# Bidirectional gated state-space mixer followed by a routed mixture-of-experts layer

A Trainium2 kernel in raw Bass, and a series of changes to it. Each change is traced through the code, then its result is given.

Each pass of `Fori(0, B)` handles one sequence in phases that Pool, the scalar engine, PE and the vector engine close together through `phase_end` and s_phase. In the scan phase, 8 steps of 512 tokens pass through a four-tap convolution: `tap0` on the scalar engine starts acc, `taps` on the vector engine finishes the x channels, and `taps_bc` on Pool finishes the B/C channels before the tanh gates. The 32 chunks of 128 tokens then go through `prepare` and `scan` on PE, with `tokens_major` and `decays` on the scalar engine and `mix` and `carry` on the vector engine, in buffers and PSUM banks that alternate with `q % 2`. The state st keeps each head in its own diagonal block, so one matmul of cs with st serves both heads. In this phase semaphores with absolute counts, computed from b, the step and the chunk, order the exchanges between engines.

## The inputs

The reference program's inputs, by name, type and shape:

~~~text
L0_attn_u: float32 [2, 2048, 128]
L0_attn_in_proj_w: float32 [642, 128]
L0_attn_conv_w: float32 [384, 4]
L0_attn_conv_b: float32 [384]
L0_attn_conv_w_bw: float32 [384, 4]
L0_attn_conv_b_bw: float32 [384]
L0_attn_dt_bias: float32 [2]
L0_attn_dt_bias_bw: float32 [2]
L0_attn_A_log: float32 [2]
L0_attn_A_b_log: float32 [2]
L0_attn_D: float32 [2]
L0_attn_D_b: float32 [2]
L0_attn_norm_w: float32 [256]
L0_attn_out_proj_w: float32 [128, 256]
L0_ffn_gate_w: float32 [8, 128]
L0_ffn_gate_b: float32 [8]
L0_ffn_expert_bias: float32 [8]
L0_ffn_w1: float32 [8, 128, 512]
L0_ffn_b1: float32 [8, 512]
L0_ffn_w2: float32 [8, 512, 128]
L0_ffn_b2: float32 [8, 128]
L0_c: float32 [2, 128]
L0_wmod: float32 [128, 768]
~~~

## The kernel

This version passes the check below. Parts that the changes do not touch are left out, as marked.

~~~python
from contextlib import ExitStack
import numpy as np
import concourse.bass as bass
from concourse import mybir
F32 = mybir.dt.float32
BF16 = mybir.dt.bfloat16
ALU = mybir.AluOpType
ACT = mybir.ActivationFunctionType
AX_X = mybir.AxisListType.X
P = 128
B, L, DM = 2, 2048, 128
NH, HD, NS = 2, 128, 64
DI = NH * HD
KC = 4
HALO = KC - 1
NE, FF = 8, 512
EPS = 1e-5
TPB = L // P
BT = 4
BLK = BT * P
NBLK = TPB // BT
NG = 3
STEPS = 2 * NBLK
CHUNKS = STEPS * BT
NDT = NH
ZW = DI + NDT
FC = FF // P
MASKED = -30000.0
NTOK = B * L
REGION = NTOK + P
NSLOT = NTOK // P + NE - 1
ROW = 2 * DM + 4
def step_of(s):
    return (1, NBLK - 1 - s) if s < NBLK else (0, s - NBLK)
def chunk_of(q):
    return (1, TPB - 1 - q) if q < TPB else (0, q - TPB)
def build(nc, u, w_xbc, w_zdt, conv_w, conv_b, dt_bias, a_log, d_skip, norm_w, w_out, gate_w, gate_b,
          w1, b1, w2, b2, c_t, wmod, out):
    ctx = ExitStack()
    with ctx:
        def sb(name, shape, dt=F32):
            return ctx.enter_context(nc.sbuf_tensor(name, shape, dt))
        def sem(name):
            return ctx.enter_context(nc.semaphore(name))
        bank = [ctx.enter_context(nc.psum_tensor(f"bank{i}", [P, 512], F32)) for i in range(8)]
# ... lines 46 to 78 left out
        ARENA = sb("arena", [P, 2 * TPB * DI + NG * (L + 2 * HALO)])
        yz = ARENA[:, 0:2 * TPB * DI].rearrange("p (d t c) -> p d t c", d=2, t=TPB)
        raw = ARENA[:, 2 * TPB * DI:].rearrange("p (g c) -> p g c", g=NG)
        wm = ARENA[:, 0:6 * DM]
        wo = ARENA[:, 6 * DM:8 * DM].rearrange("p (h c) -> p h c", h=NH)
        gtmp = ARENA[:, 8 * DM:12 * DM].rearrange("p (b k c) -> p b k c", b=B, k=2)
        erow = ARENA[0:3 * NH * TPB, 12 * DM:12 * DM + 5 * P].rearrange("p (k c) -> p k c", k=5)
        xn = ARENA[:, 20 * DM:24 * DM].rearrange("p (k c) -> p k c", k=4)
        sp = ARENA[:, 24 * DM:24 * DM + 8 * 2 * NH * TPB].rearrange("p (k c) -> p k c", k=8)
        e0rep = ARENA[:, 32 * DM:32 * DM + 2 * 3 * NH * TPB].rearrange("p (d c k) -> p d c k", d=2, c=3)
        zs = sb("zs", [P, TPB, DI])
        stat = sb("stat", [P, TPB, 6])
        mv = sb("mv", [P, TPB, 2])
        ve = sb("ve", [P, TPB])
        rstd = sb("rstd", [P, TPB])
        mhalf = sb("mhalf", [P, 2 * TPB])
        dtr = sb("dtr", [P, TPB, NDT])
        NQ = 2 * NH * TPB
        biasb = sb("biasb", [P, 2 * NH, TPB])
        ab = sb("ab", [P, 2 * NH, TPB])
        dtv = sb("dtv", [P, NQ])
        av = sb("av", [P, NQ])
        etab = sb("etab", [P, 2, NQ])
        wB = sb("wB", [P, NQ])
        ssq = sb("ssq", [P, 2, TPB])
        rn = sb("rn", [P, 2, TPB])
        rt = sb("rt", [P, 2, TPB])
        hT = sb("hT", [P, 2, BLK])
        acc = sb("acc", [P, NG, BLK])
        cx = sb("cx", [P, 2, NH, BLK])
        bc = sb("bc", [P, 2, BLK])
        cc = sb("cc", [P, 2, BLK])
        cs = sb("cs", [P, 2, P])
        lseg = sb("lseg", [P, 2, NH, P])
        xt = sb("xt", [P, 2, DI])
        bs = sb("bs", [P, 2, NH, NH, NS])
        es = sb("es", [P, 2, NH, P])
        ms = sb("ms", [P, 2, NH, P])
        st = sb("st", [P, 2, DI])
        etot = sb("etot", [P, 2, TPB])
        eparts = sb("eparts", [3 * NH * TPB, 2, P], BF16)
        esplit = sb("esplit", [3 * NH * TPB, 3, P], BF16)
        pick = sb("pick", [3 * NH * TPB, TPB, P], BF16)
        ws = sb("ws", [P, 2, DI])
        vs = sb("vs", [P, 2, DI])
        junk = sb("junk", [P, DI])
        prod = sb("prod", [P, BLK])
        y1 = cx[:, 0].rearrange("p g c -> p (g c)").rearrange("p (j c) -> p j c", j=BT)
        ysum = cx[:, 1].rearrange("p g c -> p (g c)").rearrange("p (j c) -> p j c", j=BT)
        yT = acc[:, 0:2].rearrange("p g c -> p (g c)").rearrange("p (j c) -> p j c", j=BT)
        o1 = acc[:, 2].rearrange("p (j c) -> p j c", j=BT)
        xn2 = es[:, :].rearrange("p a h c -> p (a h) c")
        h2c = ms[:, :].rearrange("p a h c -> p (a h) c")
# ... lines 132 to 164 left out
        s_spe = sem("s_spe")
        s_a = sem("s_a")
        s_pfx = sem("s_pfx")
        s_etab = sem("s_etab")
        s_wB = sem("s_wB")
        s_tap0 = sem("s_tap0")
        s_tap = sem("s_tap")
        s_tapb = sem("s_tapb")
        s_prod = sem("s_prod")
        s_th = sem("s_th")
        s_gx1 = sem("s_gx1")
        s_gx = sem("s_gx")
        s_bc = sem("s_bc")
        s_cc = sem("s_cc")
        s_sn = sem("s_sn")
        s_rep = sem("s_rep")
        s_erow = sem("s_erow")
# ... lines 182 to 184 left out
        s_sg = sem("s_sg")
        s_ys = sem("s_ys")
        s_xt = sem("s_xt")
        s_e = sem("s_e")
        s_m = sem("s_m")
        s_S = sem("s_S")
        s_v = sem("s_v")
        s_yz = sem("s_yz")
# ... lines 193 to 241 left out
        def over(n):
            at[0] += n
            return ARENA[:, at[0] - n:at[0]]
        NM = NTOK // P
# ... lines 246 to 257 left out
        XR = ROW - DM
# ... lines 259 to 269 left out
        routed = nc.dram_tensor("routed_rows", (NE * REGION + P, ROW), F32, kind="Internal").ap()
# ... lines 271 to 273 left out
        def hold(eng, signal, value):
            eng.wait_ge(signal, value)
            eng.sem_inc(s_held, 1)
        def phase_end(eng, b, n):
            eng.sem_inc(s_held, 1)
            eng.drain().then_inc(s_phase, 1)
            hold(eng, s_phase, b * 12 + 4 * (n + 1))
        def col(d, h, t):
            c = (d * NH + h) * TPB + t
            return slice(c, c + 1)
        out_rows = out.rearrange("b t d -> (b t) d")
        NR = 7 + BT
# ... lines 286 to 313 left out
            def load_rows(s, k):
                first = sp_.value_load(slot_r[0:1, 0, bass.ds(s, 1)], min_val=0, max_val=NE * REGION)
                sp_.dma_start(rh[:, k, :], routed[bass.ds(first, P), 0:DM]).then_inc(s_rb[k], 16)
                sp_.dma_start(xr[:, bass.ds(s, 1), :].rearrange("p a c -> p (a c)"),
                              routed[bass.ds(first, P), DM:ROW]).then_inc(s_rb[k], 16)
# ... lines 319 to 327 left out
        NLOAD = 13 * 16
        @block.gpsimd
        def _(pool):
            n = [0]
            def link(ins):
                n[0] += 1
                ins.then_inc(s_pool0, 1)
                hold(pool, s_pool0, n[0])
# ... lines 336 to 364 left out
            W = NH * TPB
            for c in range(3):
                pv = pick[c * W:(c + 1) * W, :, :].rearrange("k t (h n) -> k t h n", h=NH)
                link(pool.memset(pick[c * W:(c + 1) * W, :, :], 0.0))
                for h in range(NH):
                    link(pool.affine_select(out=pv[:, :, h, :], in_=pv[:, :, h, :], compare_op=ALU.not_equal, fill=1.0,
                                            base=-h * TPB, pattern=[[-1, TPB], [0, NS]], channel_multiplier=1))
            hold(pool, s_load, NLOAD)
            for k in range(2 * NH):
# ... lines 374 to 377 left out
            with pool.Fori(0, B) as b:
# ... lines 379 to 382 left out
                phase_end(pool, b, 0)
                def decay_rows(q):
                    d, t = chunk_of(q)
                    if q >= 2:
                        hold(pool, s_sg, b * CHUNKS + q - 1)
                    for h in range(NH):
                        last = pool.tensor_scalar(lseg[:, q % 2, h, :], strict[:, d, :],
                                                  av[:, col(d, h, t)], 1.0, ALU.mult, ALU.mult)
                    last.then_inc(s_L, 1)
                def taps_bc(s, k):
                    d, blk = step_of(s)
                    c0 = HALO + blk * BLK + (k - HALO) * (1 - 2 * d)
                    done = b * STEPS * HALO + HALO * s + HALO - 1 - k
                    hold(pool, s_tapb, done)
                    pool.tensor_scalar(prod[:, :], raw[:, NH, c0:c0 + BLK], cw[:, d, NH, k:k + 1], 1.0,
                                       ALU.mult, ALU.mult).then_inc(s_prod, 1)
                    if k == HALO - 1:
                        hold(pool, s_tap0, b * STEPS * NG + s * NG + NG)
                    hold(pool, s_prod, done + 1)
                    pool.tensor_tensor(acc[:, NH, :], acc[:, NH, :], prod[:, :], ALU.add).then_inc(s_tapb, 1)
                def gate_x(s):
                    for g in range(NH):
                        hold(pool, s_th, b * STEPS * NG + s * NG + g + 1)
                        pool.tensor_scalar(cx[:, s % 2, g, :], cx[:, s % 2, g, :], 1.0, 1.0,
                                           ALU.add, ALU.mult).then_inc(s_gx1, 1)
                    for g in range(NH):
                        hold(pool, s_gx1, b * STEPS * NH + s * NH + g + 1)
                        pool.tensor_tensor(cx[:, s % 2, g, :], cx[:, s % 2, g, :], acc[:, g, :],
                                           ALU.mult).then_inc(s_gx, 1)
                for k in (2, 1, 0):
                    taps_bc(0, k)
                gate_x(0)
                taps_bc(1, 2)
                decay_rows(0)
                decay_rows(1)
                for q in range(CHUNKS):
                    s, j = q // BT, q % BT
                    if q + 2 < CHUNKS:
                        decay_rows(q + 2)
                    if j < 2 and s + 1 < STEPS:
                        taps_bc(s + 1, 1 - j)
                    if j == 2 and s + 1 < STEPS:
                        gate_x(s + 1)
                    if j == 3 and s + 2 < STEPS:
                        taps_bc(s + 2, 2)
                phase_end(pool, b, 1)
                pool.tensor_scalar(rt[:, :, :], ssq[:, :, :], 1.0 / DI, EPS, ALU.mult, ALU.add).then_inc(s_rt, 1)
                hold(pool, s_rt, b + 1)
                pool.tensor_tensor(rn[:, :, :], rt[:, :, :], mhalf[:, :].rearrange("p (d t) -> p d t", d=2),
                                   ALU.pow).then_inc(s_rn, 1)
                def scatter(i):
                    hold(pool, s_pos, b * NBLK + i + 1)
                    hold(pool, s_x1r, b * NBLK + i + 1)
                    for j in range(BT):
                        k = (i % 2) * BT + j
                        pool.indirect_dma_start(routed[:, :], bass.IndirectOffsetOnAxis(ap=rowat[:, k, :].bitcast(mybir.dt.uint32), axis=0),
                                                rows[:, k, :], None).then_inc(s_scat[k], 16)
# ... lines 440 to 460 left out
            pool.iota(m128, pattern=[[P, NM]], base=0, channel_multiplier=0,
                      allow_small_or_imprecise_dtypes=True).then_inc(s_tab, 1)
            pool.iota(slot_i, pattern=[[1, NSLOT]], base=0, channel_multiplier=0,
                      allow_small_or_imprecise_dtypes=True).then_inc(s_tab, 1)
            hold(pool, s_padi, 1)
            for e in range(NE):
                pool.indirect_dma_start(routed[:, :], bass.IndirectOffsetOnAxis(ap=padi[:, e:e + 1].bitcast(mybir.dt.uint32), axis=0),
                                        padrow[:, :], None).then_inc(s_pad, 16)
            def token_numbers(s, k, rk, free16):
                hold(pool, s_rb[k], rk)
                if free16 is not None:
                    hold(pool, s_out[k], free16)
                pool.tensor_copy(tok[:, k, :], xr[:, bass.ds(s, 1), DM:DM + 1].rearrange("p a c -> p (a c)")).then_inc(s_tok, 1)
            def put(s, k):
                hold(pool, s_ob, s + 1)
                hold(pool, s_tok, s + 1)
                pool.indirect_dma_start(out_rows, bass.IndirectOffsetOnAxis(ap=tok[:, k, :].bitcast(mybir.dt.uint32), axis=0),
                                        ob[:, k, :], None, bounds_check=NTOK - 1, oob_is_err=False).then_inc(s_out[k], 16)
            for s in range(4):
                token_numbers(s, s, 32, None)
# ... lines 481 to 493 left out
        def _(act):
# ... lines 495 to 498 left out
            with act.Fori(0, B) as b:
                def modulate(i):
                    hold(act, s_xT, b * TPB + 4 * i + 4)
                    if i >= 2:
                        hold(act, s_zmm, b * TPB + 4 * (i - 1))
                    act.activation(hT[:, i % 2, :], bank[i % 2][:, :], ACT.Identity,
                                   bias=modc[:, 0, bass.ds(b, 1)], scale=modc[:, 1, bass.ds(b, 1)]).then_inc(s_hT, 1)
                modulate(0)
                for i in range(NBLK):
                    if i + 1 < NBLK:
                        modulate(i + 1)
                    for j in range(BT):
                        n, t = BT * i + j, BT * (NBLK - 1 - i) + j
                        pz = bank[5 + n % 3]
                        act.wait_ge(s_zmm, b * TPB + n + 1)
                        act.activation(zs[:, t, :], pz[:, 0:DI], ACT.Silu)
                        act.activation(dtr[:, t, :], pz[:, DI:ZW], ACT.Identity).then_inc(s_z, 1)
                act.wait_ge(s_spe, b * 4 + 1)
                act.activation(sp[:, 2, :], sp[:, 1, :], ACT.Exp, scale=-1.0).then_inc(s_spe, 1)
                act.wait_ge(s_spe, b * 4 + 3)
                act.activation(sp[:, 4, :], sp[:, 3, :], ACT.Ln).then_inc(s_spe, 1)
                act.wait_ge(s_pfx, b + 1)
                act.activation(etab[:, :, :], bank[5][:, 0:2 * NQ].rearrange("p (k c) -> p k c", k=2), ACT.Exp)
                act.activation(etot[:, :, :], bank[5][:, 2 * NQ:2 * NQ + 2 * TPB].rearrange("p (d t) -> p d t", d=2),
                               ACT.Exp).then_inc(s_etab, 1)
                phase_end(act, b, 0)
                def tap0(s):
                    d, k = step_of(s)
                    if s >= 1:
                        act.wait_ge(s_gx, b * STEPS * NH + NH * s)
                        act.wait_ge(s_bc, b * STEPS + s)
                    for g in range(NG):
                        act.activation(acc[:, g, :], raw[:, g, HALO + k * BLK:HALO + (k + 1) * BLK], ACT.Identity,
                                       bias=cb[:, d, g:g + 1], scale=cw[:, d, g, KC - 1:KC]).then_inc(s_tap0, 1)
                def tanhs(s):
                    if s >= 2:
                        act.wait_ge(s_sg, b * CHUNKS + BT * (s - 1))
                    act.wait_ge(s_tap, b * STEPS * 6 + 6 * (s + 1))
                    for g in range(NH):
                        act.activation(cx[:, s % 2, g, :], acc[:, g, :], ACT.Tanh).then_inc(s_th, 1)
                    act.wait_ge(s_tapb, b * STEPS * 3 + 3 * (s + 1))
                    act.activation(bc[:, s % 2, :], acc[:, NH, :], ACT.Tanh).then_inc(s_th, 1)
                def two_c(s):
                    act.wait_ge(s_bc, b * STEPS + s + 1)
                    if s >= 2:
                        act.wait_ge(s_m, b * CHUNKS + BT * (s - 1))
                    act.activation(cc[0:NS, s % 2, :], bc[NS:2 * NS, s % 2, :], ACT.Copy)
                    act.activation(cc[NS:2 * NS, s % 2, :], bc[NS:2 * NS, s % 2, :], ACT.Copy).then_inc(s_cc, 1)
                def tokens_major(q):
                    d, t = chunk_of(q)
                    tx = bank[q % 2]
                    act.wait_ge(s_tx, b * CHUNKS + q + 1)
                    if q >= 2:
                        act.wait_ge(s_ys, b * CHUNKS + q - 1)
                        act.wait_ge(s_v, b * CHUNKS + q - 1)
                    act.activation(xt[:, q % 2, :], tx[:, 0:DI], ACT.Copy)
                    for h in range(NH):
                        act.activation(bs[:, q % 2, h, h, :], tx[:, DI:DI + NS], ACT.Copy, scale=wB[:, col(d, h, t)])
                    for h in range(NH):
                        last = act.activation(ws[:, q % 2, h * HD:(h + 1) * HD], tx[:, h * HD:(h + 1) * HD], ACT.Copy,
                                              scale=dsk[:, d * NH + h:d * NH + h + 1])
                    last.then_inc(s_xt, 1)
                def decays(q):
                    act.wait_ge(s_sg, b * CHUNKS + q + 1)
                    if q >= 2:
                        act.wait_ge(s_m, b * CHUNKS + q - 1)
                    act.activation(es[:, q % 2, :, :], bank[2 + q % 2][:, 0:DI].rearrange("p (h i) -> p h i", h=NH),
                                   ACT.Exp).then_inc(s_e, 1)
                def squares(q):
                    d, t = chunk_of(q)
                    act.wait_ge(s_yz, b * CHUNKS + q + 1)
                    if q >= 1:
                        act.wait_ge(s_sq, b * CHUNKS + q)
                    act.activation(junk[:, :], yz[:, d, t, :], ACT.Square,
                                   accum_out=ssq[:, d, t:t + 1]).then_inc(s_sq, 1)
                tap0(0)
                tanhs(0)
                two_c(0)
                tap0(1)
                tokens_major(0)
                decays(0)
                for q in range(CHUNKS):
                    s, j = q // BT, q % BT
                    if q + 1 < CHUNKS:
                        tokens_major(q + 1)
                        decays(q + 1)
                    if q >= 2:
                        squares(q - 2)
                    if j == 1 and s + 1 < STEPS:
                        tanhs(s + 1)
                    if j == 2 and s + 1 < STEPS:
                        two_c(s + 1)
                        if s + 2 < STEPS:
                            tap0(s + 2)
                squares(CHUNKS - 2)
                squares(CHUNKS - 1)
                phase_end(act, b, 1)
                hold(act, s_rn, b + 1)
                def forward(i):
                    if i >= 1:
                        act.wait_ge(s_ysum, b * NBLK + i)
                    for j in range(BT):
                        t = BT * i + j
                        last = act.activation(y1[:, j, :], yz[:, 0, t, :], ACT.Copy, scale=rn[:, 0, t:t + 1])
                    last.then_inc(s_y1, 1)
                def out_T(i):
                    act.wait_ge(s_yTm, b * NBLK + i + 1)
                    if i >= 1:
                        act.wait_ge(s_o, b * NBLK + i)
                    for k in range(2):
                        last = act.activation(yT[:, 2 * k:2 * k + 2, :], bank[k][:, :].rearrange("p (j c) -> p j c", j=2),
                                              ACT.Copy)
                    last.then_inc(s_yT, 1)
                forward(0)
                forward(1)
                out_T(0)
                for i in range(NBLK):
# ... lines 616 to 621 left out
                    if i >= 1:
                        act.wait_ge(s_lgm, g)
                    act.activation(h2c, bank[4 + i % 2][:, :].rearrange("p (j c) -> p j c", j=BT), ACT.Copy).then_inc(s_h2c, 1)
                phase_end(act, b, 2)
            def rows_T(s, a, first):
                act.wait_ge(s_eT, s + 1)
                if not first:
                    act.wait_ge(s_h1, s - 1)
                act.activation(hTs[:, a, :], bank[a][:, 0:P], ACT.Copy).then_inc(s_eTc, 1)
            def rectify(s, a, first):
                act.wait_ge(s_hx, s + 1)
                if not first:
                    act.wait_ge(s_y2, s - 1)
                act.activation(hr[:, a, :], bank[4 + a][:, :], ACT.Relu).then_inc(s_hr, 1)
# ... lines 636 to 649 left out
        def _(pe):
# ... lines 651 to 660 left out
            with pe.Fori(0, B) as b:
                def turn(i):
                    for j in range(BT):
                        n = BT * i + j
                        pe.wait_ge(s_xn, b * TPB + n + 1)
                        if i >= 2 and j == 0:
                            pe.wait_ge(s_hT, b * NBLK + i - 1)
                        pe.transpose(bank[i % 2][:, j * P:(j + 1) * P], xn[:, n % 4, :], ident[:, :]).then_inc(s_xT, 1)
                turn(0)
                for i in range(NBLK):
# ... lines 671 to 673 left out
                    for g in range(NG):
                        if i >= 1:
                            pe.wait_ge(s_raw, b * NBLK * NG + NG * (i - 1) + g + 1)
                        pe.matmul(bank[2 + g][:, :], wx[:, g * P:(g + 1) * P], hT[:, i % 2, :],
                                  start=True, stop=True).then_inc(s_rawmm, 1)
                    for j in range(BT):
                        n = BT * i + j
                        if n >= 3:
                            pe.wait_ge(s_z, b * TPB + n - 2)
                        pe.matmul(bank[5 + n % 3][:, 0:ZW], hT[:, i % 2, j * P:(j + 1) * P], wz[:, :],
                                  start=True, stop=True).then_inc(s_zmm, 1)
                pe.wait_ge(s_a, b + 1)
                W = NH * TPB
# ... lines 687 to 701 left out
                def prepare(q):
                    d, t = chunk_of(q)
                    s, j = q // BT, q % BT
                    c0 = (t % BT) * P
                    tx, sg = bank[q % 2], bank[2 + q % 2]
                    if j == 0:
                        pe.wait_ge(s_gx, b * STEPS * NH + NH * (s + 1))
                        pe.wait_ge(s_cc, b * STEPS + s + 1)
                    if q >= 2:
                        pe.wait_ge(s_xt, b * CHUNKS + q - 1)
                    for h in range(NH):
                        pe.transpose(tx[:, h * HD:(h + 1) * HD], cx[:, s % 2, h, c0:c0 + P], ident[:, :])
                    pe.transpose(tx[:, DI:DI + NS], bc[0:NS, s % 2, c0:c0 + P], ident[0:NS, 0:NS]).then_inc(s_tx, 1)
                    if q >= 2:
                        pe.wait_ge(s_m, b * CHUNKS + q - 1)
                    pe.matmul(sg[:, DI:DI + P], bc[0:NS, s % 2, c0:c0 + P], cc[0:NS, s % 2, c0:c0 + P],
                              start=True, stop=True)
                    pe.matmul(sg[:, DI + P:DI + 2 * P], pick[:, t, :], eparts[:, d, :], start=True, stop=True)
                    pe.matmul(sg[:, 0:DI], identb[:, :], negm[:, d, :, :].rearrange("p h i -> p (h i)"),
                              start=True, stop=False, skip_group_check=True)
                    pe.wait_ge(s_L, b * CHUNKS + q + 1)
                    for h in range(NH):
                        last = pe.matmul(sg[:, h * P:(h + 1) * P], lseg[:, q % 2, h, :], incl[:, d, :],
                                         start=False, stop=True, skip_group_check=True)
                    last.then_inc(s_sg, 1)
                def scan(q):
                    d, t = chunk_of(q)
                    ys, sn = bank[4 + q % 2], bank[6 + q % 2]
                    pe.wait_ge(s_xt, b * CHUNKS + q + 1)
                    if q >= 2:
                        pe.wait_ge(s_S, b * CHUNKS + q - 1)
                    if q % TPB != TPB - 1:
                        for h in range(NH):
                            last = pe.matmul(sn[:, h * HD:(h + 1) * HD], bs[:, q % 2, h].rearrange("p g n -> p (g n)"),
                                             xt[:, q % 2, h * HD:(h + 1) * HD], start=True, stop=True)
                        last.then_inc(s_sn, 1)
                    pe.wait_ge(s_m, b * CHUNKS + q + 1)
                    if q >= 2:
                        pe.wait_ge(s_v, b * CHUNKS + q - 1)
                    for h in range(NH):
                        pe.matmul(ys[:, h * HD:(h + 1) * HD], ms[:, q % 2, h, :], xt[:, q % 2, h * HD:(h + 1) * HD],
                                  start=(h == 0), stop=False, skip_group_check=True)
                    if q >= 1:
                        pe.wait_ge(s_S, b * CHUNKS + q)
                    pe.matmul(ys[:, 0:DI], cs[:, q % 2, :], st[:, q % 2, :], start=False, stop=True,
                              skip_group_check=True).then_inc(s_ys, 1)
                prepare(0)
                for q in range(CHUNKS):
                    if q + 1 < CHUNKS:
                        prepare(q + 1)
                    scan(q)
                phase_end(pe, b, 1)
                def y_turn(i):
                    pe.wait_ge(s_ysum, b * NBLK + i + 1)
                    if i >= 1:
                        pe.wait_ge(s_yT, b * NBLK + i)
                    for j in range(BT):
                        for h in range(NH):
                            c0 = (j % 2) * DI + h * P
                            last = pe.transpose(bank[j // 2][:, c0:c0 + P], ysum[:, j, h * P:(h + 1) * P], ident[:, :])
                    last.then_inc(s_yTm, 1)
                def project(i):
                    pe.wait_ge(s_yT, b * NBLK + i + 1)
                    if i >= 2:
                        pe.wait_ge(s_o1, b * NBLK + i - 1)
                    for j in range(BT):
                        for h in range(NH):
                            last = pe.matmul(bank[2 + i % 2][:, j * DM:(j + 1) * DM], yT[:, j, h * P:(h + 1) * P],
                                             won[:, h, :], start=(h == 0), stop=(h == NH - 1))
                    last.then_inc(s_o, 1)
                def ranks(i):
                    pe.wait_ge(s_hot, b * NBLK + i + 1)
                    bk = bank[6 + i % 2]
                    W = BT * NE
                    hv = hot[:, i % 2].rearrange("p j e -> p (j e)")
                    pe.matmul(bk[:, W:2 * W], strict[:, 1, :], hv, start=True, stop=True)
                    pe.matmul(bk[:, 2 * W:3 * W], ones[:, :], hv, start=True, stop=True).then_inc(s_rank, 1)
                y_turn(0)
                project(0)
# ... lines 781 to 805 left out
            def turn_rows(s, a, k, rk, first):
                pe.wait_ge(s_rb[k], rk)
                if not first:
                    pe.wait_ge(s_eTc, s - 1)
                pe.transpose(bank[a][:, 0:P], rh[:, k, :], ident[:, :]).then_inc(s_eT, 1)
            def hidden(s, a, first, e):
                pe.wait_ge(s_eTc, s + 1)
                if not first:
                    pe.wait_ge(s_hb, s - 1)
                pe.matmul(bank[2 + a][:, :], hTs[:, a, :], w1s[:, bass.ds(e, 1), :].rearrange("p a f -> p (a f)"),
                          start=True, stop=True).then_inc(s_h1, 1)
            def turn_hidden(s, a, first):
                pe.wait_ge(s_hb, s + 1)
                if not first:
                    pe.wait_ge(s_hr, s - 1)
                for f in range(FC):
                    last = pe.transpose(bank[4 + a][:, f * P:(f + 1) * P], hb[:, a, f * P:(f + 1) * P], ident[:, :])
                last.then_inc(s_hx, 1)
            def down(s, a, first, e):
                pe.wait_ge(s_hr, s + 1)
                if not first:
                    pe.wait_ge(s_yo1, s - 1)
                for f in range(FC):
                    last = pe.matmul(bank[6 + a][:, 0:DM], hr[:, a, f * P:(f + 1) * P],
                                     w2s[:, bass.ds(e, 1), f, :].rearrange("p a c -> p (a c)"),
                                     start=(f == 0), stop=(f == FC - 1))
                last.then_inc(s_y2, 1)
            def expert_of(s):
                return pe.value_load(slot_r[0:1, 1, bass.ds(s, 1)], min_val=0, max_val=NE - 1)
# ... lines 835 to 860 left out
        def _(dve):
# ... lines 862 to 865 left out
            def link0(ins):
                n0[0] += 1
                ins.then_inc(s_dve0, 1)
                dve.wait_ge(s_dve0, n0[0])
# ... lines 870 to 872 left out
            for h in range(NH):
                dve.tensor_scalar(won[:, h, :], wo[:, h, :], nw[:, h:h + 1], None, ALU.mult)
            dve.tensor_scalar(cw[:, :, :, :], cw[:, :, :, :], 0.5, None, ALU.mult)
            dve.tensor_scalar(cb[:, :, :], cb[:, :, :], 0.5, None, ALU.mult)
            dve.tensor_tensor(gb_sum[:, :], gbias[:, 0, :], gbias[:, 1, :], ALU.add)
            link0(dve.tensor_scalar(sp[:, 0, 0:2 * NH], ab[:, :, 0], -1.0, None, ALU.mult))
            for k in range(2 * NH):
                last = dve.tensor_scalar(ab[:, k, :], ones[:, 0:TPB], sp[:, 0, k:k + 1], None, ALU.mult)
            for g in range(NG):
                dve.memset(raw[:, g, 0:HALO], 0.0)
                dve.memset(raw[:, g, HALO + L:HALO + L + HALO], 0.0)
            dve.memset(bs[:, :, :, :, :], 0.0)
            link0(dve.memset(st[:, 0, :], 0.0))
            dve.wait_ge(s_pe0, 1)
            dve.tensor_copy(modc[:, 0, :], bank[0][:, 0:B])
            link0(dve.tensor_scalar(modc[:, 1, :], bank[0][:, B:2 * B], 1.0, None, ALU.add))
            for b in range(B):
                dve.tensor_copy(row[:, b, 0:3, :], bank[1 + 2 * b][:, 0:3 * DM].rearrange("p (k c) -> p k c", k=3))
# ... lines 891 to 907 left out
            with dve.Fori(0, B) as b:
# ... lines 909 to 914 left out
                def normed(i):
                    for j in range(BT):
                        n, t = BT * i + j, BT * (NBLK - 1 - i) + j
                        if n >= 4:
                            dve.wait_ge(s_xT, b * TPB + n - 3)
                        dve.tensor_scalar(xn[:, n % 4, :], xs[:, b * TPB + t, :], mv[:, t, 0:1], rstd[:, t:t + 1],
                                          ALU.subtract, ALU.mult).then_inc(s_xn, 1)
                normed(0)
                for i in range(NBLK):
# ... lines 924 to 926 left out
                    for g in range(NG):
                        dve.wait_ge(s_rawmm, b * NBLK * NG + NG * i + g + 1)
                        dve.tensor_copy(raw[:, g, HALO + k * BLK:HALO + (k + 1) * BLK], bank[2 + g][:, :]).then_inc(s_raw, 1)
                NL = 7
                cnt = [0]
                def link(ins):
                    cnt[0] += 1
                    ins.then_inc(s_dve, 1)
                    dve.wait_ge(s_dve, b * NL + cnt[0])
# ... lines 936 to 941 left out
                link(dve.tensor_scalar(sp[:, 5, :], sp[:, 0, :], -1.0, None, ALU.mult))
                dve.tensor_tensor(sp[:, 1, :], sp[:, 0, :], sp[:, 5, :], ALU.max).then_inc(s_spe, 1)
                dve.wait_ge(s_spe, b * 4 + 2)
                dve.tensor_scalar(sp[:, 3, :], sp[:, 2, :], 1.0, None, ALU.add).then_inc(s_spe, 1)
                dve.wait_ge(s_spe, b * 4 + 4)
                link(dve.tensor_scalar(sp[:, 5, :], sp[:, 3, :], -1.0, None, ALU.add))
# ... lines 948 to 954 left out
                assert cnt[0] == NL
                dve.tensor_tensor(sp[:, 4, :], sp[:, 4, :], sp[:, 6, :], ALU.add).then_inc(s_wB, 1)
                dve.wait_ge(s_wB, b * 4 + 1)
                dve.tensor_tensor(dtv[:, :], sp[:, 4, :], sp[:, 0, :], ALU.add).then_inc(s_wB, 1)
                dve.wait_ge(s_wB, b * 4 + 2)
                dve.tensor_tensor(av[:, :], dtv[:, :], ab[:, :, :].rearrange("p k t -> p (k t)"), ALU.mult).then_inc(s_a, 1)
# ... lines 961 to 963 left out
                last.then_inc(s_rep, 1)
                dve.tensor_tensor(wB[:, :], etab[:, 1, :], dtv[:, :], ALU.mult).then_inc(s_wB, 2)
                dve.wait_ge(s_erow, b + 1)
                W = NH * TPB
                def split(ins, n):
                    ins.then_inc(s_split, 1)
                    dve.wait_ge(s_split, b * 10 + n)
# ... lines 971 to 981 left out
                def taps(s, k):
                    d, blk = step_of(s)
                    off = (k - HALO) * (1 - 2 * d)
                    n = HALO - 1 - k
                    c0 = HALO + blk * BLK + off
                    for g in range(NH):
                        if n == 0:
                            dve.wait_ge(s_tap0, b * STEPS * NG + s * NG + g + 1)
                        else:
                            dve.wait_ge(s_tap, b * STEPS * 6 + 6 * s + 2 * (n - 1) + g + 1)
                        dve.scalar_tensor_tensor(out=acc[:, g, :], in0=raw[:, g, c0:c0 + BLK],
                                                 scalar=cw[:, d, g, k:k + 1], in1=acc[:, g, :],
                                                 op0=ALU.mult, op1=ALU.add).then_inc(s_tap, 1)
                def gate_bc(s):
                    dve.wait_ge(s_th, b * STEPS * NG + NG * (s + 1))
                    dve.scalar_tensor_tensor(out=bc[:, s % 2, :], in0=bc[:, s % 2, :], scalar=1.0, in1=acc[:, NH, :],
                                             op0=ALU.add, op1=ALU.mult).then_inc(s_bc, 1)
                def mix(q):
                    d, t = chunk_of(q)
                    sg = bank[2 + q % 2]
                    c0 = (t % BT) * P
                    dve.wait_ge(s_e, b * CHUNKS + q + 1)
                    if q >= 2:
                        dve.wait_ge(s_ys, b * CHUNKS + q - 1)
                    for h in range(NH):
                        dve.scalar_tensor_tensor(out=ms[:, q % 2, h, :], in0=es[:, q % 2, h, :],
                                                 scalar=dtv[:, col(d, h, t)], in1=sg[:, DI:DI + P],
                                                 op0=ALU.mult, op1=ALU.mult)
                    dve.tensor_tensor(cs[:, q % 2, :], cc[:, (q // BT) % 2, c0:c0 + P], sg[:, DI + P:DI + 2 * P],
                                      ALU.mult).then_inc(s_m, 1)
                def carry(q):
                    d, t = chunk_of(q)
                    if q >= 1:
                        dve.wait_ge(s_ys, b * CHUNKS + q)
                        dve.wait_ge(s_S, b * CHUNKS + q)
                    if q % TPB == TPB - 1:
                        dve.memset(st[:, (q + 1) % 2, :], 0.0).then_inc(s_S, 1)
                        return
                    dve.wait_ge(s_sn, b * (CHUNKS - 2) + q + 1 - q // TPB)
                    dve.scalar_tensor_tensor(out=st[:, (q + 1) % 2, :], in0=st[:, q % 2, :], scalar=etot[:, d, t:t + 1],
                                             in1=bank[6 + q % 2][:, 0:DI], op0=ALU.mult, op1=ALU.add).then_inc(s_S, 1)
                for k in (2, 1, 0):
                    taps(0, k)
                gate_bc(0)
                taps(1, 2)
                mix(0)
                for q in range(CHUNKS):
                    d, t = chunk_of(q)
                    s, j = q // BT, q % BT
                    if q + 1 < CHUNKS:
                        mix(q + 1)
                    carry(q)
                    if j < 2 and s + 1 < STEPS:
                        taps(s + 1, 1 - j)
                    if j == 2 and s + 1 < STEPS:
                        gate_bc(s + 1)
                    if j == 3 and s + 2 < STEPS:
                        taps(s + 2, 2)
                    dve.wait_ge(s_xt, b * CHUNKS + q + 1)
                    dve.wait_ge(s_ys, b * CHUNKS + q + 1)
                    dve.tensor_tensor(vs[:, q % 2, :], bank[4 + q % 2][:, 0:DI], ws[:, q % 2, :], ALU.add).then_inc(s_v, 1)
                    dve.wait_ge(s_v, b * CHUNKS + q + 1)
                    dve.tensor_tensor(yz[:, d, t, :], vs[:, q % 2, :], zs[:, t, :], ALU.mult).then_inc(s_yz, 1)
                phase_end(dve, b, 1)
                dve.wait_ge(s_rn, b + 1)
                def both(i):
                    dve.wait_ge(s_y1, b * NBLK + i + 1)
                    if i >= 1:
                        dve.wait_ge(s_yTm, b * NBLK + i)
                    for j in range(BT):
                        t = BT * i + j
                        last = dve.scalar_tensor_tensor(out=ysum[:, j, :], in0=yz[:, 1, t, :], scalar=rn[:, 1, t:t + 1],
                                                        in1=y1[:, j, :], op0=ALU.mult, op1=ALU.add)
                    last.then_inc(s_ysum, 1)
                def step(g, ins, n):
                    ins.then_inc(s_rt_dve, 1)
                    dve.wait_ge(s_rt_dve, NR * g + n)
# ... lines 1059 to 1072 left out
                def place(i):
                    g, a = b * NBLK + i, i % 2
                    W = BT * NE
# ... lines 1076 to 1128 left out
            def tab(ins):
                nt[0] += 1
                ins.then_inc(s_tab, 1)
                dve.wait_ge(s_tab, 2 + nt[0])
# ... lines 1133 to 1161 left out
            def bias1(s, a, first):
                e = dve.value_load(slot_r[0:1, 1, bass.ds(s, 1)], min_val=0, max_val=NE - 1)
                dve.wait_ge(s_h1, s + 1)
                if not first:
                    dve.wait_ge(s_hx, s - 1)
                dve.tensor_tensor(hb[:, a, :], bank[2 + a][:, :], b1s[:, bass.ds(e, 1), :].rearrange("p a f -> p (a f)"),
                                  ALU.add).then_inc(s_hb, 1)
# ... lines 1169 to 1187 left out
            def dve_step(r, k, it):
                if it is None:
                    if 0 <= r + 1 < NSLOT:
                        bias1(r + 1, (r + 1) % 2, r + 1 < 2)
                    if r >= 1:
                        combine(r - 1, (r - 1) % 2, (r - 1) % 4, 32 * ((r - 1) // 4) + 32, r - 1 < 4, 16 * ((r - 1) // 4))
                else:
                    bias1(r + 1, (k + 1) % 2, False)
                    combine(r - 1, (k + 1) % 2, (k + 3) % 4, 32 * it + 32 * ((k + 3) // 4), False,
                            16 * it + 16 * ((k + 3) // 4) - 16)
# ... lines 1198 to 1204 left out
_INS = ["u", "w_xbc", "w_zdt", "conv_w", "conv_b", "dt_bias", "a_log", "d_skip", "norm_w", "w_out", "gate_w", "gate_b",
        "w1", "b1", "w2", "b2", "c_t", "wmod"]
def kernel(**inputs):
# ... lines 1208 to 1213 left out
    def channels(fw, bw):
        return _np.stack([v.reshape((NG, P) + v.shape[1:]) for v in (fw, bw)]).swapaxes(0, 2).swapaxes(1, 2)
# ... lines 1216 to 1237 left out
    for name in _INS:
        a = _np.ascontiguousarray(laid[name])
        arrays[f"in_{name}_dram"] = a
        args.append(nc.dram_tensor(f"in_{name}_dram", a.shape, _mybir.dt.from_np(a.dtype), kind="ExternalInput").ap())
    args.append(nc.dram_tensor("out_0_dram", (B, L, DM), F32, kind="ExternalOutput").ap())
# ... lines 1243 to 1246 left out
~~~

## The check

Each version is built for the chip and then run in the instruction-level simulator with its race detector on. The run must end, and the outputs must be finite and agree with the reference within bounds. A version can fail by a data race (a PSUM bank conflict among them), a semaphore race, a deadlock, NaN or inf, wrong values, a read of memory that it has not written, or a refusal by the build. The simulator fills memory that was never written with NaN and refuses most reads of bytes that still belong to an earlier tile.

## Change 1, to the kernel above

~~~diff
--- before.py
+++ after.py
@@ -83,9 +83,6 @@
         wo = ARENA[:, 6 * DM:8 * DM].rearrange("p (h c) -> p h c", h=NH)
         gtmp = ARENA[:, 8 * DM:12 * DM].rearrange("p (b k c) -> p b k c", b=B, k=2)
         erow = ARENA[0:3 * NH * TPB, 12 * DM:12 * DM + 5 * P].rearrange("p (k c) -> p k c", k=5)
-        xn = ARENA[:, 20 * DM:24 * DM].rearrange("p (k c) -> p k c", k=4)
-        sp = ARENA[:, 24 * DM:24 * DM + 8 * 2 * NH * TPB].rearrange("p (k c) -> p k c", k=8)
-        e0rep = ARENA[:, 32 * DM:32 * DM + 2 * 3 * NH * TPB].rearrange("p (d c k) -> p d c k", d=2, c=3)
         zs = sb("zs", [P, TPB, DI])
         stat = sb("stat", [P, TPB, 6])
         mv = sb("mv", [P, TPB, 2])
@@ -94,6 +91,7 @@
         mhalf = sb("mhalf", [P, 2 * TPB])
         dtr = sb("dtr", [P, TPB, NDT])
         NQ = 2 * NH * TPB
+        sp = sb("sp", [P, 8, NQ])
         biasb = sb("biasb", [P, 2 * NH, TPB])
         ab = sb("ab", [P, 2 * NH, TPB])
         dtv = sb("dtv", [P, NQ])
@@ -103,6 +101,7 @@
         ssq = sb("ssq", [P, 2, TPB])
         rn = sb("rn", [P, 2, TPB])
         rt = sb("rt", [P, 2, TPB])
+        xn = sb("xn", [P, 4, DM])
         hT = sb("hT", [P, 2, BLK])
         acc = sb("acc", [P, NG, BLK])
         cx = sb("cx", [P, 2, NH, BLK])
@@ -111,11 +110,12 @@
         cs = sb("cs", [P, 2, P])
         lseg = sb("lseg", [P, 2, NH, P])
         xt = sb("xt", [P, 2, DI])
-        bs = sb("bs", [P, 2, NH, NH, NS])
+        bs = sb("bs", [P, 2, NH, NS])
         es = sb("es", [P, 2, NH, P])
         ms = sb("ms", [P, 2, NH, P])
-        st = sb("st", [P, 2, DI])
+        st = sb("st", [P, 2, HD])
         etot = sb("etot", [P, 2, TPB])
+        e0rep = sb("e0rep", [P, 2, 3, NH * TPB])
         eparts = sb("eparts", [3 * NH * TPB, 2, P], BF16)
         esplit = sb("esplit", [3 * NH * TPB, 3, P], BF16)
         pick = sb("pick", [3 * NH * TPB, TPB, P], BF16)
@@ -553,7 +553,7 @@
                         act.wait_ge(s_v, b * CHUNKS + q - 1)
                     act.activation(xt[:, q % 2, :], tx[:, 0:DI], ACT.Copy)
                     for h in range(NH):
-                        act.activation(bs[:, q % 2, h, h, :], tx[:, DI:DI + NS], ACT.Copy, scale=wB[:, col(d, h, t)])
+                        act.activation(bs[:, q % 2, h, :], tx[:, DI:DI + NS], ACT.Copy, scale=wB[:, col(d, h, t)])
                     for h in range(NH):
                         last = act.activation(ws[:, q % 2, h * HD:(h + 1) * HD], tx[:, h * HD:(h + 1) * HD], ACT.Copy,
                                               scale=dsk[:, d * NH + h:d * NH + h + 1])
@@ -732,7 +732,7 @@
                         pe.wait_ge(s_S, b * CHUNKS + q - 1)
                     if q % TPB != TPB - 1:
                         for h in range(NH):
-                            last = pe.matmul(sn[:, h * HD:(h + 1) * HD], bs[:, q % 2, h].rearrange("p g n -> p (g n)"),
+                            last = pe.matmul(sn[h * NS:(h + 1) * NS, 0:HD], bs[:, q % 2, h, :],
                                              xt[:, q % 2, h * HD:(h + 1) * HD], start=True, stop=True)
                         last.then_inc(s_sn, 1)
                     pe.wait_ge(s_m, b * CHUNKS + q + 1)
@@ -741,10 +741,12 @@
                     for h in range(NH):
                         pe.matmul(ys[:, h * HD:(h + 1) * HD], ms[:, q % 2, h, :], xt[:, q % 2, h * HD:(h + 1) * HD],
                                   start=(h == 0), stop=False, skip_group_check=True)
-                    if q >= 1:
-                        pe.wait_ge(s_S, b * CHUNKS + q)
-                    pe.matmul(ys[:, 0:DI], cs[:, q % 2, :], st[:, q % 2, :], start=False, stop=True,
-                              skip_group_check=True).then_inc(s_ys, 1)
+                        if h == 0 and q >= 1:
+                            pe.wait_ge(s_S, b * CHUNKS + q)
+                        last = pe.matmul(ys[:, h * HD:(h + 1) * HD], cs[h * NS:(h + 1) * NS, q % 2, :],
+                                         st[h * NS:(h + 1) * NS, q % 2, :], start=False, stop=True,
+                                         skip_group_check=True)
+                    last.then_inc(s_ys, 1)
                 prepare(0)
                 for q in range(CHUNKS):
                     if q + 1 < CHUNKS:
@@ -881,7 +883,6 @@
             for g in range(NG):
                 dve.memset(raw[:, g, 0:HALO], 0.0)
                 dve.memset(raw[:, g, HALO + L:HALO + L + HALO], 0.0)
-            dve.memset(bs[:, :, :, :, :], 0.0)
             link0(dve.memset(st[:, 0, :], 0.0))
             dve.wait_ge(s_pe0, 1)
             dve.tensor_copy(modc[:, 0, :], bank[0][:, 0:B])
@@ -1019,7 +1020,7 @@
                         return
                     dve.wait_ge(s_sn, b * (CHUNKS - 2) + q + 1 - q // TPB)
                     dve.scalar_tensor_tensor(out=st[:, (q + 1) % 2, :], in0=st[:, q % 2, :], scalar=etot[:, d, t:t + 1],
-                                             in1=bank[6 + q % 2][:, 0:DI], op0=ALU.mult, op1=ALU.add).then_inc(s_S, 1)
+                                             in1=bank[6 + q % 2][:, 0:HD], op0=ALU.mult, op1=ALU.add).then_inc(s_S, 1)
                 for k in (2, 1, 0):
                     taps(0, k)
                 gate_bc(0)
~~~

The change gives xn, sp and e0rep their own buffers outside ARENA, and packs bs and st per head, so that scan issues per-head matmuls on partition halves. Two things are to be checked: whether the partition halves written to sn agree with those of st, cs and etot for each head, and whether each head's columns of ys accumulate exactly their own two products under the single start flag.

`bs[:, q % 2, h, :]` is a stationary operand of 64 columns, so head h fills `sn[h * NS:(h + 1) * NS, 0:HD]`: partitions 0-63 for head 0, 64-127 for head 1. In the kernel above, `"p g n -> p (g n)"` put block h on the same partitions, and `etot[:, d, t:t + 1]` is still read per partition. `two_c` copies C into both halves of cc, and cs follows cc. The halves agree.

Head 0's ms matmul has `start=True` and clears the bits of the whole bank, so head 1's ms matmul overwrites columns 128-255. In program order each head's columns collect their own two products.

The two cs-by-st matmuls contract over partitions 0-63 and 64-127. They are different row tiles, and each writes all 128 partitions of `bank[4 + q % 2]`. The Trainium skill (PSUM) leaves ordering such writes to software. The s_S wait stands before the first, s_ys rises after the second, and between them is only another matmul. At `q == 0` the pair is unordered in bank 4.

Verdict: it fails with a data race.

Result: the version failed with a data race.

~~~text
PsumBankConflict: PSUM bank conflict (core 0): PE WRITE(bank4) and the earlier PE WRITE(bank4) both use PSUM bank 4, partitions 0-31, and nothing orders them: the earlier instruction is PE instruction #80 and engine PE is only synchronized with PE instructions through #68. PSUM collision: two Tensor Engine matmuls from different row tiles (stationary operands at SBUF partitions 0 and 64, tiling mode 64x128) write the same PSUM bank quadrant (partitions 0-127 and 0-127) without ordering. The PE array runs different row tiles of one tiling mode concurrently; on trn2 this is NRT error 1004 (PSUM_COLLISION) at 4 or more fp32 columns per matmul and silently wrong sums at 1-2 columns. Order the two with a semaphore wait, or put them on different banks. (neuron-cc's scheduler fences such pairs, in a pass concourse does not run; Tile serializes the accesses to each PSUM bank.)
[cut]
~~~

## Change 2, to the kernel above

~~~diff
--- before.py
+++ after.py
@@ -105,6 +105,8 @@
         rt = sb("rt", [P, 2, TPB])
         hT = sb("hT", [P, 2, BLK])
         acc = sb("acc", [P, NG, BLK])
+        accb = sb("accb", [P, BLK])
+        acc_bc = (acc[:, NH, :], accb[:, :])
         cx = sb("cx", [P, 2, NH, BLK])
         bc = sb("bc", [P, 2, BLK])
         cc = sb("cc", [P, 2, BLK])
@@ -168,6 +170,7 @@
         s_etab = sem("s_etab")
         s_wB = sem("s_wB")
         s_tap0 = sem("s_tap0")
+        s_tap0b = sem("s_tap0b")
         s_tap = sem("s_tap")
         s_tapb = sem("s_tapb")
         s_prod = sem("s_prod")
@@ -1024,6 +1027,7 @@
                     taps(0, k)
                 gate_bc(0)
                 taps(1, 2)
+                taps(1, 1)
                 mix(0)
                 for q in range(CHUNKS):
                     d, t = chunk_of(q)
@@ -1031,12 +1035,13 @@
                     if q + 1 < CHUNKS:
                         mix(q + 1)
                     carry(q)
-                    if j < 2 and s + 1 < STEPS:
-                        taps(s + 1, 1 - j)
-                    if j == 2 and s + 1 < STEPS:
+                    if j == 0 and s + 1 < STEPS:
+                        taps(s + 1, 0)
+                    if j == 1 and s + 1 < STEPS:
                         gate_bc(s + 1)
                     if j == 3 and s + 2 < STEPS:
                         taps(s + 2, 2)
+                        taps(s + 2, 1)
                     dve.wait_ge(s_xt, b * CHUNKS + q + 1)
                     dve.wait_ge(s_ys, b * CHUNKS + q + 1)
                     dve.tensor_tensor(vs[:, q % 2, :], bank[4 + q % 2][:, 0:DI], ws[:, q % 2, :], ALU.add).then_inc(s_v, 1)
~~~

The change declares accb, acc_bc and s_tap0b, and makes the vector engine issue some taps and gate_bc calls one chunk earlier. Two things are to be checked: whether the s_th wait of gate_bc at j == 1 can be met by tanhs and taps_bc in their existing places, and whether the earlier taps calls touch acc only after tap0 has written that step's values.

At `q = 4s + 1`, `gate_bc(s + 1)` waits for `NG * (s + 2)` on s_th, completed by the three activations of `tanhs(s + 1)` at the scalar engine's `j == 1`. Before them come `tokens_major(q + 1)`, `decays(q + 1)` and `squares(q - 2)`, which need s_v and s_m at q and s_yz at q - 1, all given earlier on the vector engine. `tanhs(s + 1)` needs the six s_tap increments of its step, complete with `taps(s + 1, 0)` at `j == 0`, and three of s_tapb. Pool gives the third at its `j == 1`, behind `decay_rows(q + 2)`, which needs `prepare(q)` and so `mix(q - 2)`. Nothing here lies behind `gate_bc(s + 1)`.

`taps(s + 2, 2)` waits per g for s_tap0 at `(s + 2) * NG + g + 1`, reached by the `tap0(s + 2)` write of that g. That write waits for `gate_x(s + 1)` and `gate_bc(s + 1)`, issued at `j == 2` and `j == 1`. `taps(s + 2, 1)` waits for s_tap at `6 * (s + 2) + g + 1`, the preceding tap on the same g. `taps(1, 1)` follows `taps(1, 2)` under the same waits, with 7 and 8. Every step keeps taps 2, 1, 0.

Verdict: it passes the check.

Result: the version passed the check.

## Change 3, on top of change 2

~~~diff
--- before.py
+++ after.py
@@ -175,6 +175,7 @@
         s_tapb = sem("s_tapb")
         s_prod = sem("s_prod")
         s_th = sem("s_th")
+        s_thb = sem("s_thb")
         s_gx1 = sem("s_gx1")
         s_gx = sem("s_gx")
         s_bc = sem("s_bc")
@@ -396,16 +397,17 @@
                     d, blk = step_of(s)
                     c0 = HALO + blk * BLK + (k - HALO) * (1 - 2 * d)
                     done = b * STEPS * HALO + HALO * s + HALO - 1 - k
-                    hold(pool, s_tapb, done)
+                    if s > 0 or k < HALO - 1:
+                        hold(pool, s_tapb, done)
                     pool.tensor_scalar(prod[:, :], raw[:, NH, c0:c0 + BLK], cw[:, d, NH, k:k + 1], 1.0,
                                        ALU.mult, ALU.mult).then_inc(s_prod, 1)
                     if k == HALO - 1:
-                        hold(pool, s_tap0, b * STEPS * NG + s * NG + NG)
+                        hold(pool, s_tap0b, b * STEPS + s + 1)
                     hold(pool, s_prod, done + 1)
-                    pool.tensor_tensor(acc[:, NH, :], acc[:, NH, :], prod[:, :], ALU.add).then_inc(s_tapb, 1)
+                    pool.tensor_tensor(acc_bc[s % 2], acc_bc[s % 2], prod[:, :], ALU.add).then_inc(s_tapb, 1)
                 def gate_x(s):
                     for g in range(NH):
-                        hold(pool, s_th, b * STEPS * NG + s * NG + g + 1)
+                        hold(pool, s_th, b * STEPS * NH + s * NH + g + 1)
                         pool.tensor_scalar(cx[:, s % 2, g, :], cx[:, s % 2, g, :], 1.0, 1.0,
                                            ALU.add, ALU.mult).then_inc(s_gx1, 1)
                     for g in range(NH):
@@ -414,20 +416,19 @@
                                            ALU.mult).then_inc(s_gx, 1)
                 for k in (2, 1, 0):
                     taps_bc(0, k)
+                decay_rows(0)
                 gate_x(0)
-                taps_bc(1, 2)
-                decay_rows(0)
                 decay_rows(1)
+                for k in (2, 1, 0):
+                    taps_bc(1, k)
                 for q in range(CHUNKS):
                     s, j = q // BT, q % BT
                     if q + 2 < CHUNKS:
                         decay_rows(q + 2)
-                    if j < 2 and s + 1 < STEPS:
-                        taps_bc(s + 1, 1 - j)
-                    if j == 2 and s + 1 < STEPS:
+                    if j == 1 and s + 1 < STEPS:
                         gate_x(s + 1)
-                    if j == 3 and s + 2 < STEPS:
-                        taps_bc(s + 2, 2)
+                    if j != 1 and s + 2 < STEPS:
+                        taps_bc(s + 2, {0: 2, 2: 1, 3: 0}[j])
                 phase_end(pool, b, 1)
                 pool.tensor_scalar(rt[:, :, :], ssq[:, :, :], 1.0 / DI, EPS, ALU.mult, ALU.add).then_inc(s_rt, 1)
                 hold(pool, s_rt, b + 1)
@@ -525,22 +526,27 @@
                 act.activation(etot[:, :, :], bank[5][:, 2 * NQ:2 * NQ + 2 * TPB].rearrange("p (d t) -> p d t", d=2),
                                ACT.Exp).then_inc(s_etab, 1)
                 phase_end(act, b, 0)
+                def tap0_bc(s):
+                    d, k = step_of(s)
+                    if s >= 2:
+                        act.wait_ge(s_bc, b * STEPS + s - 1)
+                    act.activation(acc_bc[s % 2], raw[:, NH, HALO + k * BLK:HALO + (k + 1) * BLK], ACT.Identity,
+                                   bias=cb[:, d, NH:NG], scale=cw[:, d, NH, KC - 1:KC]).then_inc(s_tap0b, 1)
                 def tap0(s):
                     d, k = step_of(s)
                     if s >= 1:
                         act.wait_ge(s_gx, b * STEPS * NH + NH * s)
-                        act.wait_ge(s_bc, b * STEPS + s)
-                    for g in range(NG):
+                    for g in range(NH):
                         act.activation(acc[:, g, :], raw[:, g, HALO + k * BLK:HALO + (k + 1) * BLK], ACT.Identity,
                                        bias=cb[:, d, g:g + 1], scale=cw[:, d, g, KC - 1:KC]).then_inc(s_tap0, 1)
                 def tanhs(s):
                     if s >= 2:
                         act.wait_ge(s_sg, b * CHUNKS + BT * (s - 1))
+                    act.wait_ge(s_tapb, b * STEPS * HALO + HALO * (s + 1))
+                    act.activation(bc[:, s % 2, :], acc_bc[s % 2], ACT.Tanh).then_inc(s_thb, 1)
                     act.wait_ge(s_tap, b * STEPS * 6 + 6 * (s + 1))
                     for g in range(NH):
                         act.activation(cx[:, s % 2, g, :], acc[:, g, :], ACT.Tanh).then_inc(s_th, 1)
-                    act.wait_ge(s_tapb, b * STEPS * 3 + 3 * (s + 1))
-                    act.activation(bc[:, s % 2, :], acc[:, NH, :], ACT.Tanh).then_inc(s_th, 1)
                 def two_c(s):
                     act.wait_ge(s_bc, b * STEPS + s + 1)
                     if s >= 2:
@@ -574,7 +580,9 @@
                         act.wait_ge(s_sq, b * CHUNKS + q)
                     act.activation(junk[:, :], yz[:, d, t, :], ACT.Square,
                                    accum_out=ssq[:, d, t:t + 1]).then_inc(s_sq, 1)
+                tap0_bc(0)
                 tap0(0)
+                tap0_bc(1)
                 tanhs(0)
                 two_c(0)
                 tap0(1)
@@ -989,15 +997,15 @@
                     c0 = HALO + blk * BLK + off
                     for g in range(NH):
                         if n == 0:
-                            dve.wait_ge(s_tap0, b * STEPS * NG + s * NG + g + 1)
+                            dve.wait_ge(s_tap0, b * STEPS * NH + s * NH + g + 1)
                         else:
                             dve.wait_ge(s_tap, b * STEPS * 6 + 6 * s + 2 * (n - 1) + g + 1)
                         dve.scalar_tensor_tensor(out=acc[:, g, :], in0=raw[:, g, c0:c0 + BLK],
                                                  scalar=cw[:, d, g, k:k + 1], in1=acc[:, g, :],
                                                  op0=ALU.mult, op1=ALU.add).then_inc(s_tap, 1)
                 def gate_bc(s):
-                    dve.wait_ge(s_th, b * STEPS * NG + NG * (s + 1))
-                    dve.scalar_tensor_tensor(out=bc[:, s % 2, :], in0=bc[:, s % 2, :], scalar=1.0, in1=acc[:, NH, :],
+                    dve.wait_ge(s_thb, b * STEPS + s + 1)
+                    dve.scalar_tensor_tensor(out=bc[:, s % 2, :], in0=bc[:, s % 2, :], scalar=1.0, in1=acc_bc[s % 2],
                                              op0=ALU.add, op1=ALU.mult).then_inc(s_bc, 1)
                 def mix(q):
                     d, t = chunk_of(q)
~~~

The change double-buffers the B/C accumulator through acc_bc, splits off tap0_bc with s_tap0b and s_thb, and reorders the Pool engine's calls. Two things are to be checked: whether prod is overwritten only after its last read where the s_tapb hold is skipped, and whether every s_tap0b value that taps_bc waits for is reached by the tap0_bc calls issued.

The condition `s > 0 or k < HALO - 1` drops the s_tapb hold only for tap 2 of step 0. In pass 0 taps_bc has not yet read prod. In pass 1 the previous reader is the add of `taps_bc(7, 0)`; `tanhs(7)` waits for all 24 s_tapb increments before the scalar engine reaches `phase_end(act, b, 1)`, and Pool holds on s_phase for that. prod is safe.

`taps_bc(s, 2)` holds for s_tap0b at `b * STEPS + s + 1`, so the steps of pass 0 ask for 1 to 8. The scalar engine calls `tap0_bc(0)` and `tap0_bc(1)`, two increments per pass. At `q == 0` Pool issues `decay_rows(2)`, enters `taps_bc(2, 2)` and stops, wanting 3 with 2 present.

s_L then stands at 3. `prepare(3)` on PE wants 4 before its lseg matmuls, so s_sg stays at 3. `decays(3)` on the scalar engine wants s_sg at 4 and stops too. The next tap0_bc lies in the next pass of `act.Fori(0, B)`, behind that wait. Pool waits for the scalar engine, the scalar engine for PE, and PE for Pool.

Verdict: it deadlocks.

Result: the version deadlocked.

~~~text
DeadlockException: Deadlock detected!
simulate(): machine quiescent with 13 timeline(s) still parked — deadlock:
  Core 0: PL waits for ACT, ACT waits for PE, PE waits for PL.
  The program has branches, so an instruction said to be still to come may never run.
  Core 0: PL is stuck at I-651 (EventSemaphore, just before kernel.py:407): s_tap0b (Sem126) is 2 and must be >= 3. ACT I-1637 (Activation, kernel.py:533) adds 1 on each pass of its loop, and ACT is stuck in that loop at I-1723; 1 more instruction would add to it.
  Core 0: ACT is stuck at I-1723 (EventSemaphore, just before kernel.py:574): s_sg (Sem142) is 3 and must be >= 4. PE I-2649 (Matmult, kernel.py:735) adds 1 on each pass of its loop, and PE is stuck in that loop at I-2700; 31 more instructions would add to it.
[cut]
~~~

## Change 4, to the kernel above

~~~diff
--- before.py
+++ after.py
@@ -172,6 +172,7 @@
         s_tapb = sem("s_tapb")
         s_prod = sem("s_prod")
         s_th = sem("s_th")
+        s_thb = sem("s_thb")
         s_gx1 = sem("s_gx1")
         s_gx = sem("s_gx")
         s_bc = sem("s_bc")
@@ -393,7 +394,8 @@
                     d, blk = step_of(s)
                     c0 = HALO + blk * BLK + (k - HALO) * (1 - 2 * d)
                     done = b * STEPS * HALO + HALO * s + HALO - 1 - k
-                    hold(pool, s_tapb, done)
+                    if s > 0 or k < HALO - 1:
+                        hold(pool, s_tapb, done)
                     pool.tensor_scalar(prod[:, :], raw[:, NH, c0:c0 + BLK], cw[:, d, NH, k:k + 1], 1.0,
                                        ALU.mult, ALU.mult).then_inc(s_prod, 1)
                     if k == HALO - 1:
~~~

The change declares the semaphore s_thb and makes taps_bc skip its s_tapb hold for the first tap of step 0. Two things are to be checked: whether the first write of prod in each pass of the b loop is ordered after the previous pass's last read of prod, and whether declaring s_thb without a use leaves the build and the other semaphores' counts valid.

For `s == 0`, `k == 2`, `done` is `b * STEPS * HALO`, so in pass 0 the skipped hold asked for 0. In pass 1 the earlier reader of prod is the add in `taps_bc(7, 0)`, the 24th s_tapb increment of pass 0. `tanhs(7)` makes the scalar engine wait for 24 before it goes on to `phase_end(act, b, 1)`. Pool's own `phase_end(pool, b, 1)` drains, which by the Trainium skill (PSUM) waits for the engine to go idle, and then holds for s_phase at 8, four engines times two phases. Pool therefore enters pass 1 with that read finished. All other taps keep their hold.

`s_thb = sem("s_thb")` reserves one semaphore, and the diff attaches no increment or wait to it. s_prod and s_tapb rise through `then_inc` on the two tensor instructions, outside the new condition, so each still gains 24 per pass, and `done + 1` and the `3 * (s + 1)` of tanhs stay right. The skipped hold also drops one `sem_inc` of s_held, for which no printed line waits.

Verdict: it passes the check.

Result: the version passed the check.

## Change 5, on top of change 2

~~~diff
--- before.py
+++ after.py
@@ -175,6 +175,7 @@
         s_tapb = sem("s_tapb")
         s_prod = sem("s_prod")
         s_th = sem("s_th")
+        s_thb = sem("s_thb")
         s_gx1 = sem("s_gx1")
         s_gx = sem("s_gx")
         s_bc = sem("s_bc")
@@ -396,16 +397,17 @@
                     d, blk = step_of(s)
                     c0 = HALO + blk * BLK + (k - HALO) * (1 - 2 * d)
                     done = b * STEPS * HALO + HALO * s + HALO - 1 - k
-                    hold(pool, s_tapb, done)
+                    if s > 0 or k < HALO - 1:
+                        hold(pool, s_tapb, done)
                     pool.tensor_scalar(prod[:, :], raw[:, NH, c0:c0 + BLK], cw[:, d, NH, k:k + 1], 1.0,
                                        ALU.mult, ALU.mult).then_inc(s_prod, 1)
                     if k == HALO - 1:
-                        hold(pool, s_tap0, b * STEPS * NG + s * NG + NG)
+                        hold(pool, s_tap0b, b * STEPS + s + 1)
                     hold(pool, s_prod, done + 1)
-                    pool.tensor_tensor(acc[:, NH, :], acc[:, NH, :], prod[:, :], ALU.add).then_inc(s_tapb, 1)
+                    pool.tensor_tensor(acc_bc[s % 2], acc_bc[s % 2], prod[:, :], ALU.add).then_inc(s_tapb, 1)
                 def gate_x(s):
                     for g in range(NH):
-                        hold(pool, s_th, b * STEPS * NG + s * NG + g + 1)
+                        hold(pool, s_th, b * STEPS * NH + s * NH + g + 1)
                         pool.tensor_scalar(cx[:, s % 2, g, :], cx[:, s % 2, g, :], 1.0, 1.0,
                                            ALU.add, ALU.mult).then_inc(s_gx1, 1)
                     for g in range(NH):
@@ -414,20 +416,19 @@
                                            ALU.mult).then_inc(s_gx, 1)
                 for k in (2, 1, 0):
                     taps_bc(0, k)
+                decay_rows(0)
                 gate_x(0)
-                taps_bc(1, 2)
-                decay_rows(0)
                 decay_rows(1)
+                for k in (2, 1, 0):
+                    taps_bc(1, k)
                 for q in range(CHUNKS):
                     s, j = q // BT, q % BT
                     if q + 2 < CHUNKS:
                         decay_rows(q + 2)
-                    if j < 2 and s + 1 < STEPS:
-                        taps_bc(s + 1, 1 - j)
-                    if j == 2 and s + 1 < STEPS:
+                    if j == 1 and s + 1 < STEPS:
                         gate_x(s + 1)
-                    if j == 3 and s + 2 < STEPS:
-                        taps_bc(s + 2, 2)
+                    if j != 1 and s + 2 < STEPS:
+                        taps_bc(s + 2, {0: 2, 2: 1, 3: 0}[j])
                 phase_end(pool, b, 1)
                 pool.tensor_scalar(rt[:, :, :], ssq[:, :, :], 1.0 / DI, EPS, ALU.mult, ALU.add).then_inc(s_rt, 1)
                 hold(pool, s_rt, b + 1)
@@ -525,22 +526,27 @@
                 act.activation(etot[:, :, :], bank[5][:, 2 * NQ:2 * NQ + 2 * TPB].rearrange("p (d t) -> p d t", d=2),
                                ACT.Exp).then_inc(s_etab, 1)
                 phase_end(act, b, 0)
+                def tap0_bc(s):
+                    d, k = step_of(s)
+                    if s >= 2:
+                        act.wait_ge(s_bc, b * STEPS + s - 1)
+                    act.activation(acc_bc[s % 2], raw[:, NH, HALO + k * BLK:HALO + (k + 1) * BLK], ACT.Identity,
+                                   bias=cb[:, d, NH:NG], scale=cw[:, d, NH, KC - 1:KC]).then_inc(s_tap0b, 1)
                 def tap0(s):
                     d, k = step_of(s)
                     if s >= 1:
                         act.wait_ge(s_gx, b * STEPS * NH + NH * s)
-                        act.wait_ge(s_bc, b * STEPS + s)
-                    for g in range(NG):
+                    for g in range(NH):
                         act.activation(acc[:, g, :], raw[:, g, HALO + k * BLK:HALO + (k + 1) * BLK], ACT.Identity,
                                        bias=cb[:, d, g:g + 1], scale=cw[:, d, g, KC - 1:KC]).then_inc(s_tap0, 1)
                 def tanhs(s):
                     if s >= 2:
                         act.wait_ge(s_sg, b * CHUNKS + BT * (s - 1))
+                    act.wait_ge(s_tapb, b * STEPS * HALO + HALO * (s + 1))
+                    act.activation(bc[:, s % 2, :], acc_bc[s % 2], ACT.Tanh).then_inc(s_thb, 1)
                     act.wait_ge(s_tap, b * STEPS * 6 + 6 * (s + 1))
                     for g in range(NH):
                         act.activation(cx[:, s % 2, g, :], acc[:, g, :], ACT.Tanh).then_inc(s_th, 1)
-                    act.wait_ge(s_tapb, b * STEPS * 3 + 3 * (s + 1))
-                    act.activation(bc[:, s % 2, :], acc[:, NH, :], ACT.Tanh).then_inc(s_th, 1)
                 def two_c(s):
                     act.wait_ge(s_bc, b * STEPS + s + 1)
                     if s >= 2:
@@ -574,10 +580,13 @@
                         act.wait_ge(s_sq, b * CHUNKS + q)
                     act.activation(junk[:, :], yz[:, d, t, :], ACT.Square,
                                    accum_out=ssq[:, d, t:t + 1]).then_inc(s_sq, 1)
+                tap0_bc(0)
                 tap0(0)
+                tap0_bc(1)
                 tanhs(0)
                 two_c(0)
                 tap0(1)
+                tap0_bc(2)
                 tokens_major(0)
                 decays(0)
                 for q in range(CHUNKS):
@@ -587,12 +596,14 @@
                         decays(q + 1)
                     if q >= 2:
                         squares(q - 2)
+                    if j == 0 and s + 1 < STEPS:
+                        tanhs(s + 1)
                     if j == 1 and s + 1 < STEPS:
-                        tanhs(s + 1)
-                    if j == 2 and s + 1 < STEPS:
                         two_c(s + 1)
-                        if s + 2 < STEPS:
-                            tap0(s + 2)
+                    if j == 2 and s + 2 < STEPS:
+                        tap0(s + 2)
+                    if j == 3 and s + 3 < STEPS:
+                        tap0_bc(s + 3)
                 squares(CHUNKS - 2)
                 squares(CHUNKS - 1)
                 phase_end(act, b, 1)
~~~

The change double-buffers the B/C accumulator through acc_bc, adds tap0_bc with s_tap0b and s_thb, and reorders calls on the Pool and scalar engines. Two things are to be checked: whether each tap0_bc call overwrites its acc_bc half only after gate_bc has read the earlier step's values, and whether the waits of tanhs, two_c, gate_x and taps_bc can all be met in the new order.

`tap0_bc(s)` for `s >= 2` waits for s_bc at `b * STEPS + s - 1`, the increment of `gate_bc(s - 2)`, the earlier user of half `s % 2`. gate_bc itself is untouched and still has `in1=acc[:, NH, :]`, which is `acc_bc[0]` for every step. On odd steps it reads the other half, which that wait does not protect.

`tanhs(s)` now adds NH = 2 to s_th and 1 to s_thb. In pass 0, `taps(0, k)` gets s_tap0 at 1 and 2, `taps_bc(0, k)` gets s_tap0b at 1, and `tanhs(0)` gets s_tapb at 3 and s_tap at 6. `gate_x(0)` asks s_th for 1 and 2. All of these pass, and s_th stands at 2.

`gate_bc(0)` still waits for `NG * (s + 1)` = 3. The next s_th increment is in `tanhs(1)`, behind `two_c(0)` on the scalar engine, and `two_c(0)` waits for s_bc at 1, which `gate_bc(0)` adds. Each engine waits for the other. This stands ahead of `gate_bc(1)` with its wrong half, and of `taps(1, 2)`, whose s_tap0 waits still count NG per step.

Verdict: it deadlocks.

Result: the version deadlocked.

~~~text
DeadlockException: Deadlock detected!
simulate(): machine quiescent with 22 timeline(s) still parked — deadlock:
  Core 0: DVE waits for ACT, ACT waits for DVE.
  The program has branches, so an instruction said to be still to come may never run.
  Core 0: DVE is stuck at I-4835 (TensorScalarPtr, kernel.py:1011): s_th (Sem130) is 2 and must be >= 3. ACT I-1654 (Activation, kernel.
~~~
